# Layer 1 exponential/eviction and transpose/weigh order regrouped; layer 2 mixture terms shared between the Vector and Scalar engines with two buffers

A Trainium2 kernel in raw Bass, reviewed for correctness before it was run.

## The reference

~~~python
import numpy as np
import jax
import jax.numpy as jnp
def _softmax(x, axis=-1):
    return jax.nn.softmax(x, axis=axis)
def _gelu(x):
    return jax.nn.gelu(x, approximate=True)
def _silu(x):
    return jax.nn.silu(x)
def _sigmoid(x):
    return jax.nn.sigmoid(x)
def _layernorm(x, axis=-1, eps=1e-05):
    m = jnp.mean(x, axis=axis, keepdims=True)
    v = jnp.var(x, axis=axis, keepdims=True)
    return (x - m) / jnp.sqrt(v + eps)
def _scatter_add(tgt, idx, src, axis=0):
    return tgt.at[idx].add(src)
def _segment_sum(src, seg, n):
    return jax.ops.segment_sum(src, seg, n)
kernel_name = 'mk_adj_resnorm_d4_adj_r2_f84c0d'
def setup_inputs(seed: int=0):
    np.random.seed(seed)
    _w = jnp.asarray
    def _rec_inputs():
        import jax
        import jax.numpy as jnp
        _gk = jax.random.key(seed)
        x = -0.0005207 + 1.001 * jax.random.normal(jax.random.fold_in(_gk, 1), (4096, 128), jnp.float32)
        _a = jax.random.bernoulli(jax.random.fold_in(_gk, 2), 0.00390625, (4096, 4096))
        _a = jnp.logical_or(_a, jnp.eye(4096, dtype=bool))
        _af = _a.astype(jnp.float32)
        _af = _af * jax.random.uniform(jax.random.fold_in(_gk, 3), (4096, 4096), jnp.float32, 0.05, 0.00012207)
        adj = _af
        return (x, adj)
    x, adj = _rec_inputs()
    def _L0_gnn_setup():
        import jax, jax.numpy as jnp
        import numpy as np
        N_NODES = 4096
        D_FEAT = 128
        key = jax.random.key(seed)
        k1, k2, k3, k4, k5 = jax.random.split(key, 5)
        X = jax.random.normal(k1, (N_NODES, D_FEAT), dtype=jnp.float32)
        A_hat = jax.random.uniform(k2, (N_NODES, N_NODES), dtype=jnp.float32) / N_NODES
        w_global = jax.random.uniform(k3, (1,), dtype=jnp.float32)
        w_local = jax.random.uniform(k4, (N_NODES,), dtype=jnp.float32)
        W_agg = jax.random.normal(k5, (D_FEAT, D_FEAT), dtype=jnp.float32) / np.sqrt(D_FEAT)
        return {'X': X, 'A_hat': A_hat, 'w_global': w_global, 'w_local': w_local, 'W_agg': W_agg}
    _L0_gnn_all = _L0_gnn_setup()
    _L0_gnn_in = {k: v for k, v in _L0_gnn_all.items() if k in ('w_global', 'w_local', 'W_agg')}
    del _L0_gnn_all
    def _L1_gnn_setup():
        import jax, jax.numpy as jnp
        import numpy as np
        N = 4096
        D = 128
        DENSITY = 0.02
        key = jax.random.key(seed)
        k1, k2, k3, k4 = jax.random.split(key, 4)
        inputs = jax.random.normal(k1, (N, D), dtype=jnp.float32)
        vals = jax.random.uniform(k2, (N, N), dtype=jnp.float32, minval=0.1, maxval=1.0)
        mask = jax.random.uniform(k3, (N, N), dtype=jnp.float32) < DENSITY
        adj = jnp.where(mask, vals, 0.0)
        H_v = 0.1 * jax.random.normal(k4, (D, 1), dtype=jnp.float32)
        return {'inputs': inputs, 'adj': adj, 'H_v': H_v}
    _L1_gnn_all = _L1_gnn_setup()
    _L1_gnn_in = {k: v for k, v in _L1_gnn_all.items() if k in ('H_v',)}
    del _L1_gnn_all
    def _L2_gnn_setup():
        import jax, jax.numpy as jnp
        import numpy as np
        N = 10000
        D = 128
        F = 128
        K = F // 8
        key = jax.random.key(seed)
        k1, k2, k3, k4, k5 = jax.random.split(key, 5)
        h = jax.random.normal(k1, (N, D), dtype=jnp.float32)
        adj = jax.random.uniform(k2, (N, N), dtype=jnp.float32)
        W1 = jax.random.normal(k3, (D, K), dtype=jnp.float32) * 0.05
        W2 = jax.random.normal(k4, (K, D, F), dtype=jnp.float32) * 0.05
        b = jax.random.normal(k5, (K, F), dtype=jnp.float32) * 0.05
        return {'h': h, 'adj': adj, 'W1': W1, 'W2': W2, 'b': b}
    _L2_gnn_all = _L2_gnn_setup()
    _L2_gnn_in = {k: v for k, v in _L2_gnn_all.items() if k in ('W1', 'W2', 'b')}
    del _L2_gnn_all
    def _L3_gnn_setup():
        import jax, jax.numpy as jnp
        import numpy as np
        N_NODES = 8192
        D_FEAT = 128
        key = jax.random.key(seed)
        k1, k2, k3 = jax.random.split(key, 3)
        x = jax.random.normal(k1, (N_NODES, D_FEAT), dtype=jnp.float32)
        adj_matrix = jax.random.uniform(k2, (N_NODES, N_NODES), dtype=jnp.float32) / N_NODES
        W = jax.random.normal(k3, (D_FEAT, D_FEAT), dtype=jnp.float32) / np.sqrt(D_FEAT)
        b = jnp.zeros((D_FEAT,), dtype=jnp.float32)
        return {'x': x, 'adj_matrix': adj_matrix, 'W': W, 'b': b}
    _L3_gnn_all = _L3_gnn_setup()
    _L3_gnn_in = {k: v for k, v in _L3_gnn_all.items() if k in ('W', 'b')}
    del _L3_gnn_all
    return {'x': x, 'adj': adj, 'L0_gnn_w_global': _L0_gnn_in['w_global'], 'L0_gnn_w_local': _L0_gnn_in['w_local'], 'L0_gnn_W_agg': _L0_gnn_in['W_agg'], 'L1_gnn_H_v': _L1_gnn_in['H_v'], 'L2_gnn_W1': _L2_gnn_in['W1'], 'L2_gnn_W2': _L2_gnn_in['W2'], 'L2_gnn_b': _L2_gnn_in['b'], 'L3_gnn_W': _L3_gnn_in['W'], 'L3_gnn_b': _L3_gnn_in['b']}
def reference(x, adj, L0_gnn_w_global, L0_gnn_w_local, L0_gnn_W_agg, L1_gnn_H_v, L2_gnn_W1, L2_gnn_W2, L2_gnn_b, L3_gnn_W, L3_gnn_b):
    import jax
    import jax.numpy as jnp
    def _L0_gnn_ref(X, A_hat, w_global, w_local, W_agg):
        import jax, jax.numpy as jnp
        import numpy as np
        N_NODES = 4096
        D_FEAT = 128
        agg = jax.nn.relu(A_hat @ X @ W_agg)
        s = (jax.nn.sigmoid(w_global) * jax.nn.sigmoid(w_local))[:, None]
        return s * agg + X - s * X
    def _L1_gnn_ref(inputs, adj, H_v):
        import jax, jax.numpy as jnp
        import numpy as np
        N = 4096
        D = 128
        DENSITY = 0.02
        scores = jnp.squeeze(inputs @ H_v, -1)
        mask = adj != 0.0
        logits = adj * scores[None, :]
        neg = jnp.asarray(jnp.finfo(logits.dtype).min, logits.dtype)
        logits = jnp.where(mask, logits, neg)
        m = jnp.max(logits, axis=1, keepdims=True)
        e = jnp.where(mask, jnp.exp(logits - m), 0.0)
        s = jnp.sum(e, axis=1, keepdims=True)
        weights = e / jnp.where(s > 0, s, 1.0)
        return weights @ inputs
    def _L2_gnn_ref(h, adj, W1, W2, b):
        import jax, jax.numpy as jnp
        import numpy as np
        N = 10000
        D = 128
        F = 128
        K = F // 8
        node = h @ W1
        hw = jnp.einsum('nc,kcf->nkf', h, W2)
        x = jnp.einsum('nk,nkf->nf', node, hw)
        x = adj @ x
        x = x + node @ b
        return jax.nn.relu(x)
    def _L3_gnn_ref(x, adj_matrix, W, b):
        import jax, jax.numpy as jnp
        import numpy as np
        N_NODES = 8192
        D_FEAT = 128
        h = jnp.einsum('nd,ed->ne', x, W) + b
        return jnp.matmul(adj_matrix, h)
    x = _layernorm(x + _L0_gnn_ref(x, adj, L0_gnn_w_global, L0_gnn_w_local, L0_gnn_W_agg), axis=-1)
    x = _layernorm(x + _L1_gnn_ref(x, adj, L1_gnn_H_v), axis=-1)
    x = _layernorm(x + _L2_gnn_ref(x, adj, L2_gnn_W1, L2_gnn_W2, L2_gnn_b), axis=-1)
    x = _layernorm(x + _L3_gnn_ref(x, adj, L3_gnn_W, L3_gnn_b), axis=-1)
    return x
_drawn_inputs = setup_inputs
def setup_inputs(seed=0):
    import zlib
    import numpy as np
    out = dict(_drawn_inputs(seed))
    spreads = {'L3_gnn_b': (0.0, 0.1)}
    factors = {'L0_gnn_w_local': 8.0, 'L1_gnn_H_v': 4.178}
    for name, (base, spread) in spreads.items():
        noise = np.random.default_rng([zlib.crc32(name.encode()), seed]).standard_normal(out[name].shape)
        drawn = base * np.exp(spread * noise) if base else spread * noise
        out[name] = jnp.asarray(drawn.astype(out[name].dtype))
    for name, factor in factors.items():
        out[name] = (out[name] * factor).astype(out[name].dtype)
    return out
~~~

## The kernel before

This version passed the check below.

Parts that the change does not touch are left out, as marked.

~~~python
from contextlib import ExitStack
import concourse.bass as bass
from concourse import mybir
F32 = mybir.dt.float32
F32R = mybir.dt.float32r
BF16 = mybir.dt.bfloat16
ALU = mybir.AluOpType
ACT = mybir.ActivationFunctionType
P = 128
N = 4096
D = 128
TILES = N // P
GT = 4
GN = GT * P
GROUPS = N // GN
SLOT = 2048
RING = 8
PN = 2 * P
CUT = SLOT // 2
ROUND = 2 * RING
CHUNKS = RING
K = 16
EPS = 1e-5
BIG = 2.0 ** 80
def build(nc, x, adj_rows, adj_cols, w_global, w_local, w_agg, h_v, w1, w2, b2, w3t, b3, out):
    with ExitStack() as ctx:
        def sb(name, shape, dt=F32):
            return ctx.enter_context(nc.sbuf_tensor(name, shape, dt))
        def sem(name):
            return ctx.enter_context(nc.semaphore(name))
        KB = 1024
        arena = nc.sbuf_usable_end // 32 * 32 - 176 * KB
        def place(name, at_kb, shape, dt=F32):
            return nc.alloc_sbuf_tensor_at(name, shape, dt, offset=arena + at_kb * KB)
        XA = place("XA", 0, [P, TILES * D])
        XB = place("XB", 16, [P, TILES * D])
        SG = place("SG", 32, [P, TILES * D])
        h_hi = place("h_hi", 16, [P, TILES * D], F32R)
        h_lo = place("h_lo", 32, [P, TILES * D], F32R)
        ring = place("ring", 48, [P, RING, SLOT])
        eT = place("eT", 112, [P, 2, TILES, PN])
        a_hi = place("a_hi", 112, [P, 4, CUT], F32R)
        a_lo = place("a_lo", 128, [P, 4, CUT], F32R)
        w2_hi = place("w2_hi", 112, [D, K * D], F32R)
        w2_lo = place("w2_lo", 120, [D, K * D], F32R)
        terms = place("terms", 128, [P, K, D])
        s_hi = place("s_hi", 144, [P, TILES * D], F32R)
        s_lo = place("s_lo", 160, [P, TILES * D], F32R)
        w2_sb = sb("w2_sb", [P, K * D])
        penalty = w2_sb[:, :].bitcast(BF16)
        acc_sb = sb("acc_sb", [P, 4, GN])
        y = sb("y", [P, GT, D])
        xn = sb("xn", [P, GT, D])
        xT_sb = sb("xT_sb", [P, GN])
        tT_hi = sb("tT_hi", [P, 2, P], F32R)
        tT_lo = sb("tT_lo", [P, 2, P], F32R)
        ident = sb("ident", [P, P])
        wagg_sb = sb("wagg_sb", [D, D])
        w3t_sb = sb("w3t_sb", [D, D])
        w1_sb = sb("w1_sb", [D, K])
        w1_hi = sb("w1_hi", [D, K], F32R)
        w1_lo = sb("w1_lo", [D, K], F32R)
        b2_sb = sb("b2_sb", [K, D])
        b3_sb = sb("b3_sb", [1, D])
        ones_row = sb("ones_row", [1, P])
        hv_sb = sb("hv_sb", [D, 1])
        hv_wide = sb("hv_wide", [D, P])
        gate = sb("gate", [P, TILES + 1])
        gate4 = sb("gate4", [P, GT])
        stats = sb("stats", [P, GT, 6])
        mv = sb("mv", [P, GT, 2])
        var4 = sb("var4", [P, GT])
        rstd = sb("rstd", [P, GT])
        minus_half = sb("minus_half", [P, GT])
        row_max = sb("row_max", [P, GT])
        neg_max = sb("neg_max", [P, GT])
        row_sum = sb("row_sum", [P, GT])
        has_edge = sb("has_edge", [P, GT])
        inv_sum = sb("inv_sum", [P, GT])
        node_all = sb("node_all", [P, TILES * K])
        node_cur = sb("node_cur", [P, K])
        node4 = sb("node4", [P, GT * K])
        nodeT_sb = w2_sb[0:K, 0:GN]
        assert nc.sbuf_base <= arena
        acc = ctx.enter_context(nc.psum_tensor("acc", [P, 4, GN], F32))
        turn = ctx.enter_context(nc.psum_tensor("turn", [P, 2, GN], F32))
        nat = ctx.enter_context(nc.psum_tensor("nat", [P, GN], F32))
        xT = ctx.enter_context(nc.psum_tensor("xT", [P, GN], F32))
        nodeps = nat[:, 0:K]
        landed = [sem(f"landed{i}") for i in range(RING)]
        x_landed = [sem(f"x_landed{i}") for i in range(CHUNKS)]
        small_landed = sem("small_landed")
        w2_landed = sem("w2_landed")
        stored = sem("stored")
        hi_done = sem("hi_done")
        lo_done = sem("lo_done")
        used = sem("used")
        x_hi_done = sem("x_hi_done")
        x_lo_done = sem("x_lo_done")
        ident_zero = sem("ident_zero")
        consts = sem("consts")
        gate_exp = sem("gate_exp")
# ... lines 103 to 121 left out
        h_lo_done = sem("h_lo_done")
        pen_done = sem("pen_done")
        scaled = sem("scaled")
        max_done = sem("max_done")
        negmax_done = sem("negmax_done")
        exp_done = sem("exp_done")
        turned = sem("turned")
        evicted = sem("evicted")
        weighed = sem("weighed")
        waited = sem("waited")
        edge_done = sem("edge_done")
        recip_done = sem("recip_done")
        inv_done = sem("inv_done")
        w2_hi_done = sem("w2_hi_done")
        w2_cut = sem("w2_cut")
        p_xT = sem("p_xT")
        p_hi = sem("p_hi")
        p_lo = sem("p_lo")
        p_node = sem("p_node")
        p_node_saved = sem("p_node_saved")
        p_hw = sem("p_hw")
        p_hw_read = sem("p_hw_read")
        mix_done = sem("mix_done")
        mix_hi = sem("mix_hi")
        mix_lo = sem("mix_lo")
        node4_done = sem("node4_done")
        nodeT_done = sem("nodeT_done")
        nodeT_saved = sem("nodeT_saved")
        CUT2 = GROUPS * ROUND
        CUT3 = CUT2 + 4 * ROUND
        USED2 = CUT2
        USED2B = USED2 + TILES
        USED3 = USED2B + 4 * ROUND
        def cols(buf, start, width):
            return buf[:, start:start + width] if isinstance(start, int) else buf[:, bass.ds(start, width)]
        def tile(buf, t):
            return cols(buf, t * D, D)
        def group(buf, g):
            return cols(buf, g * GN, GN)
        def bank_of(b):
            return acc[:, b, :] if isinstance(b, int) else acc[:, bass.ds(b, 1), :].rearrange("p o n -> p (o n)")
        def pair(r):
            return ring[:, 2 * r:2 * r + 2, :].rearrange("p a n -> p (a n)")
        block = ctx.enter_context(nc.Block())
        @block.sync
        def _(sp):
            def load(c, src, n, after=None, value=None):
                if after is not None:
                    sp.wait_ge(after, value)
                sp.dma_start(ring[:, c, :].rearrange("p (a n) -> p a n", a=src.shape[1]), src).then_inc(landed[c], 16)
            def columns(g, c):
                if isinstance(g, int):
                    return adj_cols[g:g + 1, :, c * SLOT:(c + 1) * SLOT].rearrange("o p n -> p o n")
                return adj_cols[bass.ds(g, 1), :, c * SLOT:(c + 1) * SLOT].rearrange("o p n -> p o n")
            def wide(t):
                part = slice(t * GN, (t + 1) * GN) if isinstance(t, int) else bass.ds(t * GN, GN)
                return adj_cols[0:4, :, part].rearrange("g p n -> p g n")
            def rows(t, half):
                return adj_rows[bass.ds(t, 1), :, half * SLOT:(half + 1) * SLOT].rearrange("o p n -> p o n")
            for c in range(CHUNKS):
                sp.dma_start(group(XA, c), group(x, c)).then_inc(x_landed[c], 16)
                load(c, columns(0, c), 0)
            with sp.Fori(1, GROUPS) as g:
                for c in range(CHUNKS):
                    load(c, columns(g, c), g, lo_done, g * ROUND + (2 * (c + 1) - ROUND))
            for c in range(CHUNKS):
                load(c, rows(c // 2, c % 2), GROUPS, lo_done, (GROUPS - 1) * ROUND + 2 * (c + 1))
            with sp.Fori(1, GROUPS) as g:
                for c in range(CHUNKS):
                    load(c, rows(g * GT + c // 2, c % 2), g + GROUPS, turned, (g - 1) * (GT * CHUNKS) + 4 * (c + 1))
            sp.wait_ge(max_done, TILES)
            sp.dma_start(w2_sb[:, :], w2).then_inc(w2_landed, 16)
            for c in range(CHUNKS):
                load(c, wide(c), 16, turned, (GROUPS - 1) * (GT * CHUNKS) + 4 * (c + 1))
            with sp.Fori(1, 4) as m:
                for c in range(CHUNKS):
                    load(c, wide(m * CHUNKS + c), m + 16, used, (m - 1) * RING + (USED2 + c + 1))
            for c in range(CHUNKS):
                load(c, columns(4, c), 20, used, 3 * RING + (USED2 + c + 1))
            with sp.Fori(5, GROUPS) as g:
                for c in range(CHUNKS):
                    load(c, columns(g, c), g + 16, lo_done, (g - 5) * ROUND + (CUT2 + 2 * (c + 1)))
            with sp.Fori(0, 4) as m:
                for c in range(CHUNKS):
                    load(c, wide(m * CHUNKS + c), m + 24, lo_done, m * ROUND + (CUT3 - ROUND + 2 * (c + 1)))
# ... lines 207 to 227 left out
        def _(act):
# ... lines 229 to 232 left out
            def high(c, rounds, before):
                act.wait_ge(landed[c], rounds * 16)
                for h in range(2):
                    if before is not None and not (isinstance(before, int) and before + h < 4):
                        act.wait_ge(used, before + (h - 3))
                    act.activation(a_hi[:, (2 * c + h) % 4, :], ring[:, c, h * CUT:(h + 1) * CUT],
                                   ACT.Copy).then_inc(hi_done, 1)
            def save_acc(complete, value, bank, k=0, turned_back=None):
                act.wait_ge(complete, value)
                if turned_back is not None:
                    act.wait_ge(nat_done, turned_back)
                act.activation(acc_sb[:, k, :], bank, ACT.Copy).then_inc(acc_saved, 1)
            def keep_xn(e, dst):
                act.wait_ge(x_done, e + 1)
                act.activation(dst, xn[:, :, :].rearrange("p t d -> p (t d)"), ACT.Copy).then_inc(xn_kept, 1)
            def save_xT(n, first=False):
                act.wait_ge(xT_done, n + 1)
                if not first:
                    act.wait_ge(small_done, n)
                act.activation(xT_sb[:, :], xT[:, :], ACT.Copy).then_inc(xT_saved, 1)
            def save_scores(g):
                act.wait_ge(small_done, g + 1)
                act.activation(group(SG, g), turn[:, 0, :], ACT.Copy, scale=1.0 / BIG).then_inc(small_saved, 1)
            for c in range(CHUNKS):
                act.wait_ge(x_landed[c], 16)
                act.activation(group(s_hi, c), group(XA, c), ACT.Copy).then_inc(x_hi_done, 1)
                high(c, 1, 2 * c)
            act.wait_ge(small_landed, 16 * 8)
            act.activation(gate[:, :], gate[:, :], ACT.Exp, scale=-1.0).then_inc(gate_exp, 1)
            act.activation(w1_hi[:, :], w1_sb[:, :], ACT.Copy).then_inc(w1_hi_done, 1)
            def layer0(g):
                first = isinstance(g, int)
                for c in range(CHUNKS):
                    high(c, g + 1, g * ROUND + 2 * c)
                    if c == 1:
                        save_acc(used, g * ROUND, bank_of(0 if first else (g - 1) % 4),
                                 turned_back=None if first else g - 1)
                        if not first:
                            save_scores(g - 2)
                    if c == 6:
                        keep_xn(g - 1, group(XB, g - 1))
                    if c == 7:
                        save_xT(g - 1, first=first)
            layer0(1)
            with act.Fori(2, GROUPS) as g:
                layer0(g)
            last = GROUPS - 1
            save_acc(used, GROUPS * ROUND, bank_of(last % 4), turned_back=last)
            save_scores(last - 1)
            save_xT(last)
            save_scores(last)
            keep_xn(last, group(XB, last))
            def exponential(g, r, first=False):
                act.wait_ge(negmax_done, g * GT + (r + 1))
                if r == 0 and not first:
                    act.wait_ge(inv_done, g)
                act.activation(pair(r), pair(r), ACT.Exp, bias=neg_max[:, r:r + 1], scale=BIG,
                               accum_out=row_sum[:, r:r + 1]).then_inc(exp_done, 1)
            def evict(g, r):
                for c in range(CHUNKS):
                    act.wait_ge(turned, g * (GT * CHUNKS) + (r * CHUNKS + c + 1))
                    act.activation(eT[:, r // 2, 4 * c:4 * c + 4, (r % 2) * P:(r % 2 + 1) * P],
                                   turn[:, c % 2, :].rearrange("p (a n) -> p a n", a=4), ACT.Copy).then_inc(evicted, 1)
            def layer1(g, first=False, last=False):
                for r in range(GT):
                    if r < GT - 1:
                        exponential(g, r + 1)
                    elif not last:
                        exponential(g + 1, 0)
                    evict(g, r)
                    if r == 1 and not first:
                        save_acc(weighed, g * 2, bank_of((g + 3) % 4), turned_back=g + (GROUPS - 1))
            exponential(0, 0, first=True)
            layer1(0, first=True)
            with act.Fori(1, GROUPS - 1) as g:
                layer1(g)
            layer1(GROUPS - 1, last=True)
            act.wait_ge(w2_landed, 16)
            act.wait_ge(weighed, 2 * GROUPS - 1)
            act.activation(w2_hi[:, :], w2_sb[:, :], ACT.Copy).then_inc(w2_hi_done, 1)
            def tile_high(t, b):
                act.wait_ge(p_xT, t + 1)
                if not (isinstance(t, int) and t < 2):
                    act.wait_ge(p_hw, t * 4 - 4)
                act.activation(tT_hi[:, b, :], xT[:, 0:P], ACT.Copy).then_inc(p_hi, 1)
            def mixture_high(t):
                act.wait_ge(mix_done, t + 1)
                act.activation(tile(s_hi, t), tile(SG, t), ACT.Copy).then_inc(mix_hi, 1)
            tile_high(0, 0)
            tile_high(1, 1)
            save_acc(weighed, 2 * GROUPS, acc[:, 3, :], turned_back=2 * GROUPS - 1)
            with act.Fori(1, TILES // 2) as u:
                for b in range(2):
                    tile_high(u * 2 + b, b)
                    mixture_high(u * 2 + (b - 2))
            mixture_high(TILES - 2)
            mixture_high(TILES - 1)
            def node_in(g, first=False):
                if not first:
                    act.wait_ge(nodeT_done, g)
                act.activation(node4[:, :], cols(node_all, g * (GT * K), GT * K), ACT.Copy).then_inc(node4_done, 1)
            def node_turned(g):
                act.wait_ge(nodeT_done, g + 1)
                act.wait_ge(nat_done, g + 2 * GROUPS)
                act.activation(nodeT_sb[:, :], xT[0:K, :], ACT.Copy).then_inc(nodeT_saved, 1)
            def h_high(g):
                act.wait_ge(small_done, g + (GROUPS + 1))
                act.activation(group(h_hi, g), turn[:, 0, :], ACT.Copy).then_inc(small_saved, 1)
            def layer2(g):
                first = isinstance(g, int)
                for c in range(CHUNKS):
                    high(c, g + 17, None if first and c < 2 else (g - 4) * ROUND + (USED2B + 2 * c))
                    if c == 0:
                        node_in(g - 4, first=first)
                    if c == 1:
                        save_acc(used, USED2B, bank_of(g - 4), turned_back=g - 4 + 2 * GROUPS)
                        node_turned(g - 4)
                        if not first:
                            h_high(g - 5)
                    if c == 6:
                        keep_xn(g - 4 + 2 * GROUPS, group(XA, g - 4))
                    if c == 7:
                        save_xT(g - 4 + GROUPS)
            act.wait_ge(mix_done, TILES)
            layer2(4)
            with act.Fori(5, GROUPS) as g:
                layer2(g)
            act.wait_ge(nat_done, 2 * GROUPS + 4)
            for k in range(3):
                save_acc(used, USED2B + (k + 1) * ROUND, acc[:, k, :], k)
            for t in range(2 * RING):
                high(t % RING, 25 + t // RING, USED3 + 2 * t)
                k = 4 + t // 4
                if t == 1:
                    save_acc(used, USED3, acc[:, 3, :], 3)
                if t % 4 == 0:
                    h_high(k - 1)
# ... lines 370 to 375 left out
            h_high(7)
            with act.Fori(2, 4) as m:
                for c in range(CHUNKS):
                    high(c, m + 25, m * ROUND + (USED3 + 2 * c))
            with act.Fori(4, GROUPS - 1) as g:
                for c in range(CHUNKS):
                    high(c, g + 25, g * ROUND + (USED3 + 2 * c))
                    if c in (1, 4):
                        e = (g - 4) * 2 + c // 4
                        save_acc(used, g * ROUND + USED3, bank_of(e % 4), c // 4, turned_back=e + (3 * GROUPS - 1))
            for c in range(CHUNKS):
                high(c, GROUPS - 1 + 25, (GROUPS - 1) * ROUND + (USED3 + 2 * c))
                if c == 1:
                    save_acc(used, USED3 + 7 * ROUND, acc[:, 2, :], 2)
            save_acc(used, USED3 + 8 * ROUND, acc[:, 3, :], 3)
        @block.tensor
        def _(pe):
# ... lines 393 to 406 left out
            def turn_back(e, k, weight, extra=False):
# ... lines 408 to 410 left out
                for q in range(GT):
                    mm = pe.matmul(nat[:, q * D:(q + 1) * D], acc_sb[:, k, q * P:(q + 1) * P], weight[:, :],
                                   start=True, stop=not extra)
                    if extra:
                        mm = pe.matmul(nat[:, q * D:(q + 1) * D], nodeT_sb[:, q * P:(q + 1) * P], b2_sb[:, :],
# ... lines 416 to 422 left out
            def scores(g):
                pe.wait_ge(xT_saved, g + 1)
                if not (isinstance(g, int) and g == 0):
                    pe.wait_ge(small_saved, g)
                pe.matmul(turn[:, 0, :], hv_wide[:, :], xT_sb[:, :], start=True, stop=True).then_inc(small_done, 1)
            for c in range(CHUNKS):
                pe.wait_ge(x_lo_done, c + 1)
                group_chunk(2 * c, c, s_hi, s_lo, acc[:, 0, :])
            pe.wait_ge(small_landed, 16 * 8)
            pe.wait_ge(hv_ready, 1)
            def layer0(g, four_ago=True):
                if four_ago:
                    pe.wait_ge(acc_saved, g - 3)
                for c in range(CHUNKS):
                    group_chunk(g * ROUND + 2 * c, c, s_hi, s_lo, bank_of(g % 4))
                    if c == 1:
                        turn_back(g - 1, 0, wagg_sb)
# ... lines 440 to 443 left out
            layer0(1, four_ago=False)
            with pe.Fori(2, 4) as g:
                layer0(g, four_ago=False)
            with pe.Fori(4, GROUPS) as g:
                layer0(g)
            turn_back(GROUPS - 1, 0, wagg_sb)
# ... lines 450 to 452 left out
            def turn_rows(g, r, c):
                if c == 0:
                    pe.wait_ge(exp_done, g * GT + (r + 1))
                if not (isinstance(g, int) and g == 0 and r == 0 and c < 2):
                    pe.wait_ge(evicted, g * (GT * CHUNKS) + (r * CHUNKS + c - 1))
                for a in range(4):
                    mm = pe.transpose(turn[:, c % 2, a * P:(a + 1) * P],
                                      pair(r)[:, (4 * c + a) * P:(4 * c + a + 1) * P], ident[:, :])
                mm.then_inc(turned, 1)
            def weigh(g, half, ts, bank):
                for t in ts:
                    if t == 0 and half == 0:
                        pe.wait_ge(acc_saved, g + (GROUPS - 3))
                    if t % 4 == 0:
                        pe.wait_ge(evicted, g * (GT * CHUNKS) + ((2 * half + 1) * CHUNKS + t // 4 + 1))
                    mm = pe.matmul(bank[:, half * PN:(half + 1) * PN], tile(XB, t), eT[:, half, t, :],
                                   start=(t == 0), stop=(t == TILES - 1))
                    if t == TILES - 1:
                        mm.then_inc(weighed, 1)
            def layer1(g, first=False):
                for r in range(GT):
                    for c in range(CHUNKS):
                        turn_rows(g, r, c)
                        ts = range((r % 2) * 16 + 2 * c, (r % 2) * 16 + 2 * c + 2)
                        if r < 2 and not first:
                            weigh(g - 1, 1, ts, bank_of((g + 3) % 4))
                        if r >= 2:
                            weigh(g, 0, ts, bank_of(g % 4))
                    if r == 2 and not first:
                        turn_back(g + (GROUPS - 1), 0, ident)
            pe.wait_ge(xn_kept, GROUPS)
            layer1(0, first=True)
            with pe.Fori(1, GROUPS) as g:
                layer1(g)
            def turn_tile(t):
                if t >= TILES - GT:
                    pe.wait_ge(x_done, 2 * GROUPS)
                elif t == 0:
                    pe.wait_ge(x_done, 2 * GROUPS - 2)
                elif t == TILES - 2 * GT:
                    pe.wait_ge(x_done, 2 * GROUPS - 1)
                if t >= 1:
                    pe.wait_ge(p_lo, t)
                pe.transpose(xT[:, 0:P], tile(XA, t), ident[:, :]).then_inc(p_xT, 1)
            def node(t):
                pe.wait_ge(p_lo, t + 1)
                if t >= 1:
                    pe.wait_ge(p_node_saved, t)
                if t == 0:
                    pe.wait_ge(nat_read, 2 * GROUPS - 1)
                if t == 2:
                    pe.wait_ge(nat_read, 2 * GROUPS)
                three(nodeps, tT_hi[:, t % 2, :], tT_lo[:, t % 2, :], w1_hi[:, :], w1_lo[:, :], True, True).then_inc(p_node, 1)
            def bases(t, c):
                n = 4 * t + c
                if n >= 2:
                    pe.wait_ge(p_hw_read, n - 1)
                part = slice(c * GN, (c + 1) * GN)
                three(turn[:, c % 2, :], tT_hi[:, t % 2, :], tT_lo[:, t % 2, :], w2_hi[:, part], w2_lo[:, part],
                      True, True).then_inc(p_hw, 1)
            turn_tile(0)
            weigh(GROUPS - 1, 1, range(TILES), acc[:, 3, :])
            pe.wait_ge(w1_cut, 1)
            pe.wait_ge(w2_cut, 1)
            for t in range(2):
                if t == 0:
                    turn_tile(1)
                node(t)
                for c in range(4):
                    bases(t, c)
            pe.wait_ge(p_node_saved, 2)
            turn_back(2 * GROUPS - 1, 0, ident)
            turn_tile(2)
            for t in range(TILES):
                if t + 3 < TILES:
                    turn_tile(t + 3)
                pe.wait_ge(landed[t % RING], 16 * (2 * GROUPS + t // RING + 1))
                pe.wait_ge(mix_done, t + 1)
                for k in range(4):
                    mm = pe.matmul(acc[:, k, :], tile(SG, t), ring[:, t % RING, k * GN:(k + 1) * GN],
                                   start=(t == 0), stop=(t == TILES - 1))
                    if k == 3:
# ... lines 535 to 545 left out
            def project(g):
                pe.wait_ge(xT_saved, g + (GROUPS + 1))
                pe.wait_ge(small_saved, g + GROUPS)
                if not (isinstance(g, int) and g == 0):
                    pe.wait_ge(h_lo_done, g)
                for q in range(GT):
                    pe.matmul(turn[:, 0, q * D:(q + 1) * D], xT_sb[:, q * P:(q + 1) * P], w3t_sb[:, :],
                              start=True, stop=False)
                    mm = pe.matmul(turn[:, 0, q * D:(q + 1) * D], ones_row[:, :], b3_sb[:, :],
                                   start=False, stop=True)
                mm.then_inc(small_done, 1)
            def layer2(g):
                for c in range(CHUNKS):
                    if c == 0:
                        turn_node(g - 4)
                        pe.wait_ge(acc_saved, g + (2 * GROUPS - 3))
                    group_chunk((g - 4) * ROUND + (CUT2 + 2 * c), c, s_hi, s_lo, bank_of(g - 4))
                    if c == 1:
                        pe.wait_ge(nodeT_saved, g - 3)
# ... lines 565 to 609 left out
        def _(dve):
# ... lines 611 to 629 left out
            def norm_out(e, dst):
                dve.wait_ge(rstd_done, e + 1)
                for q in range(GT):
                    ts = dve.tensor_scalar(dst(q), y[:, q, :], mv[:, q, 0:1], rstd[:, q:q + 1],
                                           ALU.subtract, ALU.mult)
                ts.then_inc(x_done, 1)
            def in_xn(q):
                return xn[:, q, :]
# ... lines 638 to 644 left out
            dve.wait_ge(small_landed, 16 * 8)
            dve.tensor_copy(hv_wide[:, :], hv_sb[:, 0:1].to_broadcast([D, P])).then_inc(hv_ready, 1)
            dve.wait_ge(w1_hi_done, 1)
            dve.tensor_tensor(w1_lo[:, :], w1_sb[:, :], w1_hi[:, :].bitcast(F32), ALU.subtract).then_inc(w1_cut, 1)
# ... lines 649 to 653 left out
            dve.tensor_scalar(gate[:, 0:TILES], gate[:, 0:TILES], gate[:, TILES:TILES + 1], None,
                              ALU.mult).then_inc(gate_step, 1)
            dve.wait_ge(gate_step, 3)
            def residual0(g):
# ... lines 658 to 663 left out
                for q in range(GT):
                    ts = dve.tensor_scalar(y[:, q, :], y[:, q, :], gate4[:, q:q + 1], None, ALU.mult)
                ts.then_inc(y_part, 1)
            def stats0(g):
                dve.wait_ge(y_part, g * 2 + 2)
                dve.scalar_tensor_tensor(out=flat_y, in0=group(XA, g), scalar=2.0, in1=flat_y,
                                         op0=ALU.mult, op1=ALU.add).then_inc(y_done, 1)
                dve.wait_ge(y_done, g + 1)
                norm_stats(g)
# ... lines 673 to 694 left out
            def logits(g, r):
# ... lines 696 to 698 left out
                if not (isinstance(g, int) and g == 0 and r == 0):
                    dve.wait_ge(max_done, n)
                dve.tensor_scalar(penalty, pair(r), 0.0, -1.0, ALU.is_equal, ALU.mult).then_inc(pen_done, 1)
                if isinstance(g, int) and g == 0 and r == 0:
                    dve.wait_ge(small_saved, GROUPS)
                dve.tensor_tensor(pair(r), pair(r), SG[:, :], ALU.mult).then_inc(scaled, 1)
                dve.wait_ge(pen_done, n + 1)
                dve.wait_ge(scaled, n + 1)
# ... lines 707 to 709 left out
                dve.wait_ge(max_done, n + 1)
                if not (isinstance(g, int) and g == 0):
                    dve.wait_ge(exp_done, n - (GT - 1))
                dve.tensor_scalar(neg_max[:, r:r + 1], row_max[:, r:r + 1], -BIG, None,
                                  ALU.mult).then_inc(negmax_done, 1)
            def edges(g):
                if not (isinstance(g, int) and g == 0):
                    dve.wait_ge(inv_done, g)
                dve.tensor_scalar(has_edge[:, :], row_max[:, :], -0.5, None, ALU.is_gt).then_inc(edge_done, 1)
            def inverse(g):
# ... lines 720 to 722 left out
                dve.wait_ge(recip_done, g + 1)
                dve.tensor_tensor(inv_sum[:, :], inv_sum[:, :], has_edge[:, :], ALU.mult).then_inc(inv_done, 1)
            def finish1(g):
                e = g + GROUPS
                dve.wait_ge(x_done, e)
                dve.wait_ge(nat_done, e + 1)
                for q in range(GT):
                    st = dve.scalar_tensor_tensor(out=y[:, q, :], in0=nat[:, q * D:(q + 1) * D],
                                                  scalar=inv_sum[:, q:q + 1], in1=cols(XB, g * GN + q * D, D),
                                                  op0=ALU.mult, op1=ALU.add)
                st.then_inc(nat_read, 1)
                dve.wait_ge(nat_read, e + 1)
# ... lines 735 to 740 left out
            logits(1, 0)
            inverse(0)
            for r in range(1, GT):
                logits(1, r)
            edges(1)
            dve.wait_ge(xn_kept, GROUPS)
            with dve.Fori(2, GROUPS) as g:
                logits(g, 0)
                finish1(g - 2)
                inverse(g - 1)
                for r in range(1, GT):
                    logits(g, r)
                edges(g)
            finish1(GROUPS - 2)
            inverse(GROUPS - 1)
            dve.wait_ge(w2_hi_done, 1)
            dve.tensor_tensor(w2_lo[:, :], w2_sb[:, :], w2_hi[:, :].bitcast(F32), ALU.subtract).then_inc(w2_cut, 1)
            def tile_low(t, b):
                dve.wait_ge(p_hi, t + 1)
                dve.tensor_tensor(tT_lo[:, b, :], xT[:, 0:P], tT_hi[:, b, :].bitcast(F32),
                                  ALU.subtract).then_inc(p_lo, 1)
            def mixture_terms(t):
                if not (isinstance(t, int) and t == 0):
                    dve.wait_ge(mix_done, t)
                dve.wait_ge(p_node, t + 1)
                dve.tensor_copy(node_cur[:, :], nodeps)
                dve.tensor_copy(cols(node_all, t * K, K), nodeps).then_inc(p_node_saved, 1)
                dve.wait_ge(p_node_saved, t + 1)
                for c in range(4):
                    dve.wait_ge(p_hw, t * 4 + (c + 1))
                    dve.tensor_tensor(terms[:, 4 * c:4 * c + 4, :],
                                      turn[:, c % 2, :].rearrange("p (k f) -> p k f", k=4),
                                      node_cur[:, 4 * c:4 * c + 4].rearrange("p (k o) -> p k o", o=1).to_broadcast([P, 4, D]),
                                      ALU.mult).then_inc(p_hw_read, 1)
            def mixture_sum(t):
                dve.wait_ge(p_hw_read, t * 4 + 4)
                dve.tensor_reduce(tile(SG, t), terms[:, :, :].rearrange("p k f -> p f k"),
                                  mybir.AxisListType.X, ALU.add).then_inc(mix_done, 1)
            def mixture_low(t):
                dve.wait_ge(mix_hi, t + 1)
                dve.tensor_tensor(tile(s_lo, t), tile(SG, t), tile(s_hi, t).bitcast(F32),
                                  ALU.subtract).then_inc(mix_lo, 1)
            tile_low(0, 0)
            for t in range(2):
                mixture_terms(t)
                if t == 0:
                    tile_low(1, 1)
                mixture_sum(t)
            finish1(GROUPS - 1)
            tile_low(2, 0)
            with dve.Fori(1, TILES // 2 - 1) as u:
                for b in range(2):
                    mixture_terms(u * 2 + b)
                    tile_low(u * 2 + (b + 1), (b + 1) % 2)
                    mixture_sum(u * 2 + b)
                    mixture_low(u * 2 + (b - 2))
            for t in (TILES - 2, TILES - 1):
                mixture_terms(t)
                if t == TILES - 2:
                    tile_low(TILES - 1, 1)
                mixture_sum(t)
                mixture_low(t - 2)
            mixture_low(TILES - 2)
            mixture_low(TILES - 1)
            def residual2(g):
                e = g + 2 * GROUPS
                dve.wait_ge(x_done, e)
                dve.wait_ge(nat_done, e + 1)
                dve.scalar_tensor_tensor(out=flat_y, in0=nat[:, :], scalar=0.0, in1=group(XA, g),
                                         op0=ALU.max, op1=ALU.add).then_inc(nat_read, 1)
            def h_low(g):
                dve.wait_ge(small_saved, g + (GROUPS + 1))
                dve.tensor_tensor(group(h_lo, g), turn[:, 0, :], group(h_hi, g).bitcast(F32),
                                  ALU.subtract).then_inc(h_lo_done, 1)
            def out2(g):
                dve.wait_ge(xT_done, g + GROUPS)
                dve.wait_ge(xn_kept, g + GROUPS)
                norm_out(g + 2 * GROUPS, in_xn)
            def layer2(g):
                first = isinstance(g, int)
                for c in range(CHUNKS):
                    low(c, (g - 4) * ROUND + (CUT2 + 2 * c))
                    if c == 1 and not first:
                        h_low(g - 5)
                    if c == 2:
# ... lines 826 to 833 left out
            layer2(4)
            with dve.Fori(5, GROUPS) as g:
                layer2(g)
            for t in range(2 * RING):
# ... lines 838 to 848 left out
            h_low(7)
            with dve.Fori(2, 4) as m:
                for c in range(CHUNKS):
                    low(c, m * ROUND + (CUT3 + 2 * c))
# ... lines 853 to 880 left out
_OUT = (GROUPS, GT, P, D)
def kernel(**inputs):
# ... lines 883 to 903 left out
    for name, value in laid.items():
        value = np.ascontiguousarray(value)
        arrays[f"in_{name}"] = value
        args.append(nc.dram_tensor(f"in_{name}", value.shape, mybir.dt.from_np(value.dtype), kind="ExternalInput").ap())
    args.append(nc.dram_tensor("out", _OUT, F32, kind="ExternalOutput").ap())
# ... lines 909 to 912 left out
~~~

## The change

In the attention layer, the Scalar engine now empties a row's transposed blocks before it starts the next exponential. The Tensor engine does all eight `turn_rows` calls of a row before a run of sixteen weigh matmuls. In the mixture of layer 2, the products of `node_cur` with the projected bases are divided: the Vector engine takes the chunks in `turn` bank 0 and the Scalar engine takes those in bank 1. `terms` and `node_cur` get two slots by tile parity, and `p_hw_read` becomes one counter per engine, `p_even` and `p_odd`, so that the two engines work at the same time.

~~~diff
--- before.py
+++ after.py
@@ -42,9 +42,9 @@
         a_hi = place("a_hi", 112, [P, 4, CUT], F32R)
         a_lo = place("a_lo", 128, [P, 4, CUT], F32R)
         w2_hi = place("w2_hi", 112, [D, K * D], F32R)
         w2_lo = place("w2_lo", 120, [D, K * D], F32R)
-        terms = place("terms", 128, [P, K, D])
+        terms = place("terms", 128, [P, 2, K, D])
         s_hi = place("s_hi", 144, [P, TILES * D], F32R)
         s_lo = place("s_lo", 160, [P, TILES * D], F32R)
         w2_sb = sb("w2_sb", [P, K * D])
         penalty = w2_sb[:, :].bitcast(BF16)
@@ -77,9 +77,9 @@
         row_sum = sb("row_sum", [P, GT])
         has_edge = sb("has_edge", [P, GT])
         inv_sum = sb("inv_sum", [P, GT])
         node_all = sb("node_all", [P, TILES * K])
-        node_cur = sb("node_cur", [P, K])
+        node_cur = sb("node_cur", [P, 2, K])
         node4 = sb("node4", [P, GT * K])
         nodeT_sb = w2_sb[0:K, 0:GN]
         assert nc.sbuf_base <= arena
         acc = ctx.enter_context(nc.psum_tensor("acc", [P, 4, GN], F32))
@@ -139,9 +139,10 @@
         p_lo = sem("p_lo")
         p_node = sem("p_node")
         p_node_saved = sem("p_node_saved")
         p_hw = sem("p_hw")
-        p_hw_read = sem("p_hw_read")
+        p_even = sem("p_even")
+        p_odd = sem("p_odd")
         mix_done = sem("mix_done")
         mix_hi = sem("mix_hi")
         mix_lo = sem("mix_lo")
         node4_done = sem("node4_done")
@@ -294,13 +295,13 @@
                     act.activation(eT[:, r // 2, 4 * c:4 * c + 4, (r % 2) * P:(r % 2 + 1) * P],
                                    turn[:, c % 2, :].rearrange("p (a n) -> p a n", a=4), ACT.Copy).then_inc(evicted, 1)
             def layer1(g, first=False, last=False):
                 for r in range(GT):
+                    evict(g, r)
                     if r < GT - 1:
                         exponential(g, r + 1)
                     elif not last:
                         exponential(g + 1, 0)
-                    evict(g, r)
                     if r == 1 and not first:
                         save_acc(weighed, g * 2, bank_of((g + 3) % 4), turned_back=g + (GROUPS - 1))
             exponential(0, 0, first=True)
             layer1(0, first=True)
@@ -317,15 +318,34 @@
                 act.activation(tT_hi[:, b, :], xT[:, 0:P], ACT.Copy).then_inc(p_hi, 1)
             def mixture_high(t):
                 act.wait_ge(mix_done, t + 1)
                 act.activation(tile(s_hi, t), tile(SG, t), ACT.Copy).then_inc(mix_hi, 1)
+            def mixture_terms(t, b):
+                act.wait_ge(p_node_saved, t + 1)
+                if not (isinstance(t, int) and t < 2):
+                    act.wait_ge(mix_done, t - 1)
+                for c in (1, 3):
+                    act.wait_ge(p_hw, t * 4 + (c + 1))
+                    for k in range(4 * c, 4 * c + 4):
+                        term = act.activation(terms[:, b, k, :], turn[:, 1, (k % 4) * D:(k % 4 + 1) * D], ACT.Copy,
+                                              scale=node_cur[:, b, k:k + 1])
+                    term.then_inc(p_odd, 1)
             tile_high(0, 0)
+            save_acc(weighed, 2 * GROUPS, acc[:, 3, :], turned_back=2 * GROUPS - 1)
             tile_high(1, 1)
-            save_acc(weighed, 2 * GROUPS, acc[:, 3, :], turned_back=2 * GROUPS - 1)
-            with act.Fori(1, TILES // 2) as u:
+            mixture_terms(0, 0)
+            mixture_terms(1, 1)
+            tile_high(2, 0)
+            with act.Fori(1, TILES // 2 - 1) as u:
                 for b in range(2):
-                    tile_high(u * 2 + b, b)
                     mixture_high(u * 2 + (b - 2))
+                    mixture_terms(u * 2 + b, b)
+                    tile_high(u * 2 + (b + 1), (b + 1) % 2)
+            for t in (TILES - 2, TILES - 1):
+                mixture_high(t - 2)
+                mixture_terms(t, t % 2)
+                if t == TILES - 2:
+                    tile_high(TILES - 1, 1)
             mixture_high(TILES - 2)
             mixture_high(TILES - 1)
             def node_in(g, first=False):
                 if not first:
@@ -472,13 +492,13 @@
             def layer1(g, first=False):
                 for r in range(GT):
                     for c in range(CHUNKS):
                         turn_rows(g, r, c)
-                        ts = range((r % 2) * 16 + 2 * c, (r % 2) * 16 + 2 * c + 2)
-                        if r < 2 and not first:
-                            weigh(g - 1, 1, ts, bank_of((g + 3) % 4))
-                        if r >= 2:
-                            weigh(g, 0, ts, bank_of(g % 4))
+                    ts = range((r % 2) * 16, (r % 2) * 16 + 16)
+                    if r < 2 and not first:
+                        weigh(g - 1, 1, ts, bank_of((g + 3) % 4))
+                    if r >= 2:
+                        weigh(g, 0, ts, bank_of(g % 4))
                     if r == 2 and not first:
                         turn_back(g + (GROUPS - 1), 0, ident)
             pe.wait_ge(xn_kept, GROUPS)
             layer1(0, first=True)
@@ -505,9 +525,9 @@
                 three(nodeps, tT_hi[:, t % 2, :], tT_lo[:, t % 2, :], w1_hi[:, :], w1_lo[:, :], True, True).then_inc(p_node, 1)
             def bases(t, c):
                 n = 4 * t + c
                 if n >= 2:
-                    pe.wait_ge(p_hw_read, n - 1)
+                    pe.wait_ge((p_even, p_odd)[c % 2], n // 2)
                 part = slice(c * GN, (c + 1) * GN)
                 three(turn[:, c % 2, :], tT_hi[:, t % 2, :], tT_lo[:, t % 2, :], w2_hi[:, part], w2_lo[:, part],
                       True, True).then_inc(p_hw, 1)
             turn_tile(0)
@@ -758,48 +778,49 @@
             def tile_low(t, b):
                 dve.wait_ge(p_hi, t + 1)
                 dve.tensor_tensor(tT_lo[:, b, :], xT[:, 0:P], tT_hi[:, b, :].bitcast(F32),
                                   ALU.subtract).then_inc(p_lo, 1)
-            def mixture_terms(t):
-                if not (isinstance(t, int) and t == 0):
-                    dve.wait_ge(mix_done, t)
+            def mixture_terms(t, b):
+                if not (isinstance(t, int) and t < 2):
+                    dve.wait_ge(mix_done, t - 1)
                 dve.wait_ge(p_node, t + 1)
-                dve.tensor_copy(node_cur[:, :], nodeps)
+                dve.tensor_copy(node_cur[:, b, :], nodeps)
                 dve.tensor_copy(cols(node_all, t * K, K), nodeps).then_inc(p_node_saved, 1)
                 dve.wait_ge(p_node_saved, t + 1)
-                for c in range(4):
+                for c in (0, 2):
                     dve.wait_ge(p_hw, t * 4 + (c + 1))
-                    dve.tensor_tensor(terms[:, 4 * c:4 * c + 4, :],
+                    dve.tensor_tensor(terms[:, b, 4 * c:4 * c + 4, :],
                                       turn[:, c % 2, :].rearrange("p (k f) -> p k f", k=4),
-                                      node_cur[:, 4 * c:4 * c + 4].rearrange("p (k o) -> p k o", o=1).to_broadcast([P, 4, D]),
-                                      ALU.mult).then_inc(p_hw_read, 1)
-            def mixture_sum(t):
-                dve.wait_ge(p_hw_read, t * 4 + 4)
-                dve.tensor_reduce(tile(SG, t), terms[:, :, :].rearrange("p k f -> p f k"),
+                                      node_cur[:, b, 4 * c:4 * c + 4].rearrange("p (k o) -> p k o", o=1).to_broadcast([P, 4, D]),
+                                      ALU.mult).then_inc(p_even, 1)
+            def mixture_sum(t, b):
+                dve.wait_ge(p_even, t * 2 + 2)
+                dve.wait_ge(p_odd, t * 2 + 2)
+                dve.tensor_reduce(tile(SG, t), terms[:, b, :, :].rearrange("p k f -> p f k"),
                                   mybir.AxisListType.X, ALU.add).then_inc(mix_done, 1)
             def mixture_low(t):
                 dve.wait_ge(mix_hi, t + 1)
                 dve.tensor_tensor(tile(s_lo, t), tile(SG, t), tile(s_hi, t).bitcast(F32),
                                   ALU.subtract).then_inc(mix_lo, 1)
             tile_low(0, 0)
             for t in range(2):
-                mixture_terms(t)
+                mixture_terms(t, t)
                 if t == 0:
                     tile_low(1, 1)
-                mixture_sum(t)
+                mixture_sum(t, t)
             finish1(GROUPS - 1)
             tile_low(2, 0)
             with dve.Fori(1, TILES // 2 - 1) as u:
                 for b in range(2):
-                    mixture_terms(u * 2 + b)
+                    mixture_terms(u * 2 + b, b)
                     tile_low(u * 2 + (b + 1), (b + 1) % 2)
-                    mixture_sum(u * 2 + b)
+                    mixture_sum(u * 2 + b, b)
                     mixture_low(u * 2 + (b - 2))
             for t in (TILES - 2, TILES - 1):
-                mixture_terms(t)
+                mixture_terms(t, t % 2)
                 if t == TILES - 2:
                     tile_low(TILES - 1, 1)
-                mixture_sum(t)
+                mixture_sum(t, t % 2)
                 mixture_low(t - 2)
             mixture_low(TILES - 2)
             mixture_low(TILES - 1)
             def residual2(g):
~~~

## The check

The check is the build for the chip, then a run in the instruction-level simulator with its race detector on. The run must end, and the outputs must be finite and agree with the reference within bounds. The ways it can end:

A. it passes
B. a data race: two accesses to the same memory (SBUF, PSUM or DRAM) that nothing orders, a PSUM bank conflict among them
C. a semaphore race: a wait that different increments can meet, or an increment or clear that is not ordered with a wait and can change what the wait sees
D. deadlock or hang: instructions wait on each other for ever, whether the build finds the cycle, the simulator stops, or the run times out
E. NaN or inf turns up in an output or on the way
F. wrong values: finite, but they differ from the reference by more than the check allows
G. a read of memory that was never written or still holds another tile's data, or an access out of bounds
H. the build refuses the kernel: no space, an operand or instruction that the hardware rules do not allow, or a check of the builder such as low-precision accumulation
I. the chip stops the program with an error

## The review, before the run

**Space.** `terms` `[P, 2, K, D]` is 16 KB, so it covers 128 to 144 KB of the arena and ends where `s_hi` starts. Those bytes are still inside half 0 of `eT` (112 to 144 KB). Half 0 is last read by `weigh(7, 0)`. ACT waits `weighed >= 2 * GROUPS - 1` before `w2_hi`, and DVE gets there through `p_hw`, which PE raises later. `a_lo` later covers both slots. ACT waits `mix_done >= TILES` before `high`, and that count implies every `p_odd`. `node_cur` grows by 64 bytes. The visible `sb` tensors sum to about 30.7 KB. With about 208 KB usable the arena starts near 32 KB, so `assert nc.sbuf_base <= arena` should hold.

**`turn` banks in the mixture.** PE waits `(p_even, p_odd)[c % 2], n // 2`. For n = 2, 3, 4, 5 this asks for even 1, odd 1, even 2, odd 2. Each is the number of reads of that bank up to chunk n - 2, which is the previous user. DVE raises `p_even` twice per tile and ACT raises `p_odd` twice per tile, on the last of its four activations. Each counter has one incrementing engine, so no wait can be met by the wrong increment. DVE reads only bank 0 and ACT only bank 1, so they share no bank.

**`terms` slots.** Slot b is rewritten at tile t by both engines after `mix_done >= t - 1`, which means the sum of tile t - 2 is complete. Tiles 0 and 1 use fresh slots. The reduce waits both counters for `t * 2 + 2`.

**`node_cur` slots.** ACT reads after `p_node_saved >= t + 1`. That increment sits on the second DVE copy, behind the `node_cur` copy in the same queue, as the earlier version already relied on. DVE rewrites the slot two tiles later, after a reduce that itself waited for ACT's `p_odd`.

**Start of the mixture, for a cycle.**
- ACT runs `tile_high(0)`, `save_acc`, `tile_high(1)`, terms 0, terms 1, `tile_high(2)`.
- `save_acc` needs `weighed` 16 and `nat_done` 15, and neither needs later ACT work.
- `tile_high(1)` needs `turn_tile(1)`, which needs `p_lo` 1 from DVE.
- DVE's `tile_low(1)` needs `p_hi` 2, which ACT gives before it enters terms 0.
- `turn_back(15)` needs `acc_saved` 16 and `p_node_saved` 2, and both arrive.
- `tile_high(2)` needs `p_xT` 3 and `p_hw` 4.

**Steady state.** ACT does `mixture_high(t-2)`, terms t, `tile_high(t+1)`. The last waits `p_hw >= 4t`, the bases of tile t - 1, the previous user of that `tT_hi` slot. DVE does terms t, `tile_low(t+1)`, sum t, low t - 2. PE's `turn_tile(t+3)` needs `p_lo` t + 3, hence ACT terms t + 1, whose bases should have been issued one PE pass earlier. No cycle appears.

**Trip counts.** The ACT loop covers t = 2 to 29. The tail does terms 30 and 31 and `tile_high(31)`. `mixture_high` runs 0 to 27 in the loop, then 28, 29, 30, 31. That makes 32 of each, matching DVE.

**Layer 1.** `evict(g+1, 0)` rewrites half 0 only after `turned` from `turn_rows(g+1, 0, 0)`, which PE issues after the last `weigh(g, 0)`. `evict(g, 2)` rewrites half 1 after both runs of `weigh(g-1, 1)`. The weigh waits for half 0 top out at `evicted` g*32 + 16, reachable at r = 3. `exponential(g, r+1)` behind `evict(g, r)` needs only `negmax_done`, or `inv_done` for a new group. DVE's `inverse(g-1)` needs exponentials already issued by then. `save_acc` at r = 1 needs `weighed` 2g, which PE raises before it waits on anything from r = 2. Each half's accumulation ends before the other half's `start` in that bank. That matters because the Trainium skill's PSUM page says a starting matmul clears the status bits of the whole bank.

**Operands and numerics.** `ACT.Copy` takes a `[P, 1]` scale from SBUF. The Trainium skill's ScalarE page allows pointer scales and computes in fp32, so the products match those of the old multiply. The order of the reduction is unchanged.

**Least trusted.** The PE lines after `if k == 3:` are not shown. They must issue `node(t + 2)` and its bases and must not name `p_hw_read`. The waits in `node` and `bases` fit that reading.

A 0.91, B 0.03, C 0.01, D 0.02, E 0.003, F 0.01, G 0.004, H 0.01, I 0.003

Forecast: A

## The result

The version passed the check.

## Which parts matter

Each of these was run through the same check:

- the change without its part at lines 321 to 480 (from `tile_high(0, 0)`) of the kernel before: deadlocked ("DeadlockException: Deadlock detected! / simulate(): machine quiescent with 15 timeline(s) still parked — deadlock: /   core 0 I-3118: parked on DeviceAcquire { device: Engine { engine: PE, component: WAIT_STAGE }, role: OTHER, parts: DeviceParts { mask: 65535, mode: 0 } }")

## Why

The ACT half of the mixture is tied to PE and DVE by `p_odd`, and the one run with a part left out bears on it. That run kept the old code from `tile_high(0, 0)` on, so it had the old ACT mixture sequence and the old interleaved `weigh` calls in PE's `layer1`. It ended in "Deadlock detected!" with "15 timeline(s) still parked". The printed line names the PE wait stage but no semaphore.

Reading the code gives the chain. The old ACT sequence never calls `mixture_terms`, so nothing raises `p_odd`.
- **PE.** After `bases(0, 0)` and `bases(0, 1)`, which wait on neither counter, `bases(0, 2)` waits `p_even >= 1`. DVE supplies that from chunk 0. `bases(0, 3)` has n = 3 and waits `p_odd >= 1`, which never comes.
- **DVE.** It gets past chunks 0 and 2 and `tile_low(1, 1)`, then stops in `mixture_sum(0, 0)` at `dve.wait_ge(p_odd, t * 2 + 2)`.
- **ACT.** After `save_acc` it enters the loop and stops in the first `tile_high`, for tile 2. Its first wait is `p_xT >= 3`, and PE issues `turn_tile(2)` only after `bases(0, 3)`; the `p_hw >= 4` behind it needs `bases(0, 3)` too.

Read this way, the old weigh order that came back in that run is not the cause. Its waits still top out at counts that earlier `evict` calls supply. No run separates the two.

In the full change each wait named below has a source.
- **`turn` banks.** Chunk n may overwrite its bank once `(p_even, p_odd)[c % 2]` reaches `n // 2`, the number of earlier reads of that bank. Keeping `n - 1` from the single counter would ask, from n = 3 on, for up to twice what the half-rate counter can hold at that point, and by reading would hang (not run).
- **`terms` slots.** Tile t reuses the slot of tile t - 2. Both engines first wait `mix_done, t - 1`, so the reduce of tile t - 2 has ended. On ACT that count is also implied by `mixture_high(t - 2)`, which stands before terms of t and waits `mix_done, t + 1` for its own tile number, and by `p_node_saved, t + 1`, which DVE raises after its own `mix_done` wait.
- **`mixture_sum`.** It reads products of two engines and waits both counters at `t * 2 + 2`. Dropping the `p_odd` wait would leave the read of ACT's two chunks unordered with ACT's writes at tiles 0, 1 and 31 (not run).
- **`node_cur`.** ACT reads it after `p_node_saved, t + 1`, raised by the DVE copy that follows the `node_cur` copy. Its reuse two tiles later lies behind a reduce that had waited for ACT.
- **ACT order.** ACT runs `tile_high(1, 1)` before `mixture_terms(0, 0)`. DVE's `tile_low(1, 1)` can therefore go before `mixture_sum(0, 0)`. In the loop ACT runs `mixture_high(t - 2)`, terms of t, then `tile_high(t + 1)`. DVE's `tile_low(t + 1)` lies after its own terms of t, so neither engine waits on the other's later work.

ACT's calls count out. Tiles 0 and 1 come before the loop, the loop covers 2 to 29, and the tail does 30 and 31, as on DVE.

In layer 1, `evict(g + 1, 0)` overwrites half 0 of `eT` only after `turned` from PE transposes that stand behind the last `weigh(g, 0)`. `exponential(g, 2)` precedes `save_acc`, and the `weighed` count that `save_acc` needs is raised by PE at the end of its r = 1.

The evidence does not settle whether the layer 1 regrouping matters by itself. Several connecting PE lines are left out, so the steady state after tile 1 rests on the pass as well as on reading.

## On a chip

The pass does not show whether dividing the products between two engines, or the regrouped layer 1, saves time; nothing shown measures it. The `node_cur` handover carries its increment only on the following copy, so on silicon it relies on Vector instructions completing in order, and no chip run is shown.

## The review in hindsight

The forecast was right. The deciding step was the count in "For n = 2, 3, 4, 5 this asks for even 1, odd 1, even 2, odd 2", together with the walk through the start of the mixture. That walk placed `tile_high(1)` ahead of ACT's first terms, the chain that closes the cycle question. The run with the ACT sequence left out fits the same reading: without ACT's terms, the odd waits have no source.

One sentence is stronger than its support. Its clause "so the products match those of the old multiply" was inferred from fp32 compute. The pass shows agreement with the reference within bounds, not equality with the old products. This did not affect the forecast.

## What to carry to other kernels

When one progress counter is divided into one per engine, recompute every wait on the old counter from the number of increments each new one will have, and write out the first few values. Check that the engine now responsible for a counter really runs the code that raises it, in an order its consumers can reach: in the run that left out ACT's mixture sequence together with the new weigh order, this kernel deadlocked. For a buffer shared by two producers and doubled by parity, check that the consumer waits for both producers and that each producer waits, directly or through an earlier wait, for the consumer of two rounds before.
